# A change to a kernel

A Trainium2 kernel in raw Bass. Each change is traced through the code before it is run; then its result is given, and at the end why.

## The inputs

From the reference program:

~~~python
kernel_name = 'mk_seq_preln_d2_jaxref_r8_71c4a5'
~~~

The reference program's inputs, by name, type and shape:

~~~text
L0_attn_hidden_states: float32 [4, 512, 256]
L0_attn_W_in: float32 [4384, 256]
L0_attn_conv_w: float32 [2304, 4]
L0_attn_conv_b: float32 [2304]
L0_attn_dt_bias: float32 [32]
L0_attn_A_log: float32 [32]
L0_attn_D_param: float32 [32]
L0_attn_norm_w: float32 [2048]
L0_attn_W_out: float32 [256, 2048]
L0_ffn_w1: float32 [704, 256]
L0_ffn_w2: float32 [704, 256]
L0_ffn_w3: float32 [256, 704]
L1_attn_W_qkv: float32 [256, 768]
L1_attn_W_o: float32 [256, 256]
L1_ffn_gate_w: float32 [64, 256]
L1_ffn_e_bias: float32 [64]
L1_ffn_w1: float32 [64, 128, 256]
L1_ffn_w2: float32 [64, 256, 128]
L1_ffn_shared_up_w: float32 [512, 256]
L1_ffn_shared_down_w: float32 [256, 512]
~~~

## The kernel

This version passes the check below. Parts that the changes do not touch are left out, as marked.

~~~python
from contextlib import ExitStack
import numpy as np
import concourse.bass as bass
from concourse import mybir
ALU = mybir.AluOpType
ACT = mybir.ActivationFunctionType
AX = mybir.AxisListType
F32 = mybir.dt.float32
F16 = mybir.dt.float16
BF16 = mybir.dt.bfloat16
U32 = mybir.dt.uint32
P = 128
B, L, D = 4, 512, 256
T = L // P
KD = D // P
NTOK = B * L
H, HP, N = 32, 64, 128
INTER = H * HP
TAPS = 4
XS, BC, CC, DTC = INTER, 2 * INTER, 2 * INTER + N, 2 * INTER + 2 * N
PROJ = DTC + H
CT = (INTER + 2 * N) // P
G = 4
GH = H // G
GF = INTER // G
GK = GF // P
UNITS = T * G
FF = 704
FT = (FF + P - 1) // P
AH, AD = 16, 16
MROWS, BROWS = 3, 12
QPARTS, KPARTS = (0, 0, 1, 1, 0, 2), (0, 1, 0, 1, 2, 0)
ROWS = BROWS + len(QPARTS) * AD
AV = 2 * AD
AQ = 4
AGROUPS = [(t, q) for half in range(2) for t in range(T) for q in range(half * 2, half * 2 + 2)]
AUNITS = [(g, t, q * AQ + h, T // (t + 1) or 1) for g, (t, q) in enumerate(AGROUPS)
          for h in range(0, AQ, T // (t + 1) or 1)]
E, TOPK, NG, TKG, CAP = 64, 6, 8, 4, 64
EG = E // NG
SCALE = 2.5
SH = 512
ST = SH // P
XW = D + E + 1
PAIRS = E // 2
SUMS = 4
CONSTS = dict(ident=P, upto=P, after=P, before=P, ones=P, iota8=NG, iota64=E, slot0=E, noslot=T * 8, sum0=2,
              tokid=NTOK // P, empty=1, eps=1)
PARAMS = dict(convw=CT * TAPS, convb=CT, dtb=H, alog=H, dpar=H, normw=INTER // P, gw=KD * E, ebias=E)
EPS = 1e-5
BIG = 1e30
class Signal:
    def __init__(self, sem, step, per_trip, start):
        self.sem, self.step, self.per_trip, self.start = sem, step, per_trip, start
        self.count = self.most = 0
    def inc(self, instruction):
        self.count += 1
        self.most = max(self.most, self.count)
        instruction.then_inc(self.sem, self.step)
    def new_trip(self):
        self.count = 0
    def free_at_first(self, engine):
        for _ in range(self.start):
            engine.drain().then_inc(self.sem, self.step)
    def upto(self, k, b=None):
        value = (self.start + k) * self.step
        return value if b is None else b * (self.per_trip * self.step) + value
def build(nc, a, per_trip):
    with ExitStack() as ctx:
        signals = {}
        def sb(name, shape, dt=F32):
            return ctx.enter_context(nc.sbuf_tensor(name, shape, dt))
        def signal(name, step=1, start=0):
            s = Signal(ctx.enter_context(nc.semaphore(name)), step, per_trip.get(name, 0), start)
            signals[name] = s
            return s
        pb = [ctx.enter_context(nc.psum_tensor(f"bank{i}", [P, 512], F32)) for i in range(8)]
        xslot = nc.dram_tensor("xslot", (1 + E * CAP + T * TOPK * P, XW), F32).ap()
        acc = nc.dram_tensor("acc", (SUMS * (NTOK + CAP), D), F32).ap()
        win = sb("win", [P, KD, PROJ])
        wout = sb("wout", [P, INTER // P, D])
        small = {}
        for group, fields in (("consts", CONSTS), ("params", PARAMS)):
# ... lines 84 to 93 left out
        after = small["after"]
        before = small["before"]
        slot0 = small["slot0"]
        noslot = small["noslot"]
        sum0 = small["sum0"]
# ... lines 99 to 114 left out
        rms = sb("rms", [P, T])
        warm_out = sb("warm_out", [1, 16])
        rstd = sb("rstd", [P, T])
        pool_a = sb("pool_a", [P, T * INTER])
        pool_b = sb("pool_b", [P, T * INTER])
        pool_c = sb("pool_c", [P, 8192])
        xtok = pool_a[:, :].rearrange("p (t f) -> p t f", t=T)
        sz = pool_b[:, :].rearrange("p (t f) -> p t f", t=T)
        def carve(buf, at, n, dt=F32):
            ap = buf[:, at:at + n]
            return ap if dt == F32 else ap.bitcast(dt)
# ... lines 126 to 133 left out
        BT = sb("BT", [P, L])
# ... lines 135 to 143 left out
        S = sb("S", [P, INTER])
# ... lines 145 to 199 left out
        hs = carve(pool_b, 1024, ST * L).rearrange("p (f n) -> p f n", f=ST)
        nos = carve(pool_c, 5760, 32)
        slots = sb("slots", [P, T, 8], U32)
        WB = 8
        w1m = [carve(pool_a, i * 512, 512).rearrange("p (e k i) -> p e k i", e=2, k=KD) for i in range(WB)]
        w2m = [carve(pool_a, 4096 + i * 512, 512).rearrange("p (e n) -> p e n", e=2) for i in range(WB)]
        xd = [carve(pool_b, i * XW, XW) for i in range(WB)]
        xdT = [carve(pool_b, 2592 + i * 256, 256).rearrange("p (k s) -> p k s", k=KD) for i in range(2)]
        hr = [carve(pool_b, 3104 + i * P, P) for i in range(2)]
        hq = [carve(pool_b, 3360 + i * P, P) for i in range(2)]
        ys = [carve(pool_b, 3616 + i * D, D) for i in range(WB)]
        target = [sb(f"target{i}", [P, 1], U32) for i in range(WB)]
# ... lines 212 to 224 left out
        rows_done = signal("rows_done")
# ... lines 226 to 251 left out
        scattered = signal("scattered", 16)
        wm_loaded = [signal(f"wm_loaded{i}", 16) for i in range(WB)]
        xd_loaded = [signal(f"xd_loaded{i}", 16) for i in range(WB)]
        xdT_mm, xdT_ready, h_mm, hr_ready, hq_ready, y_mm, ys_ready, target_ready = (
            signal(n) for n in ("xdT_mm", "xdT_ready", "h_mm", "hr_ready", "hq_ready", "y_mm", "ys_ready", "target_ready"))
        added = [signal(f"added{i}", 16) for i in range(2)]
# ... lines 258 to 261 left out
        n_stage = {n: 0 for n in stage}
        def settle(eng):
            eng.sem_inc(settled.sem, 1)
        def stage_end(name, eng, b):
            n_stage[name] += 1
            settle(eng)
            stage[name].inc(eng.drain())
            for other in stage:
                if other != name:
                    eng.wait_ge(stage[other].sem, stage[other].upto(n_stage[name], b))
        attention_steps, ready = [], 0
        of_group = [[n for n, u in enumerate(AUNITS) if u[0] == g] for g in range(len(AGROUPS))]
# ... lines 274 to 286 left out
        attention_steps += [("values", len(AUNITS) - 2), ("values", len(AUNITS) - 1)]
        for g in range(len(AGROUPS)):
            i = attention_steps.index(("values", of_group[g][-1]))
            attention_steps.insert(min(i + 3, len(attention_steps)), ("turn", g))
        i = attention_steps.index(("rows", len(AGROUPS) - 1))
        attention_steps.insert(i + 3, ("turn outputs", 0))
        attention_steps.insert(i + 6, ("project", 0))
        attention_steps += [("turn outputs", 1), ("project", 1)]
        of_pair_done = [max(g for g, (t, _) in enumerate(AGROUPS) if t // 2 == p) + 1 for p in range(2)]
        down_bank = (0, 6, 7, 1)
        NEXT = 4
        def tile_count(n, t):
            return T * (n - 1) + t + 1
        def pair_count(n, p):
            return 2 * (n - 1) + p + 1
        def norm_out(n):
            return {1: pob, 3: xrow}.get(n, xn)
        def norm_in(n):
            return xnext if n in (0, NEXT) else xb
        def rounds(eng, body):
            body(0, True, False)
            with eng.Fori(1, PAIRS // WB - 1) as r:
                body(r, False, False)
            body(PAIRS // WB - 1, False, True)
        def earliest(r, i):
            return i < 2 and isinstance(r, int) and r == 0
        def load_sums(eng, g, half):
            for j in range(2):
                eng.wait_ge(added[j].sem, 16 * PAIRS // 2)
            for q in range(2 * half, 2 * half + 2):
                r0 = q * (NTOK + CAP) + g * L
                sums_loaded[g].inc(eng.dma_start(part_sum[g][q].rearrange("p (t d) -> p t d", t=T),
                                                     acc[r0:r0 + L, :].rearrange("(t p) d -> p t d", p=P)))
# ... lines 320 to 328 left out
        def _(sp):
            def rows_of(x, b):
                return x.rearrange("b (t p) d -> b p t d", p=P)[bass.ds(b, 1)].rearrange("b p t d -> p (b t) d")
            xnext_loaded.inc(sp.dma_start(xnext, rows_of(a["x"], 0)))
            for name in ("consts", "params"):
                w_small_loaded.inc(sp.dma_start(small[name][:, :], a[name]))
            for dst, src in ffn_loads:
                w_ffn_loaded.inc(sp.dma_start(dst, src))
            for lo, hi in ((INTER, PROJ), (0, INTER)):
                w_in_loaded[lo == 0].inc(sp.dma_start(win[:, :, lo:hi], a["win"][:, :, lo:hi]))
            w_out_loaded.inc(sp.dma_start(wout[:, :, :], a["wout"]))
            def row(b, following):
                sp.wait_ge(stored.sem, b * 16)
                x_loaded.inc(sp.dma_start(xb[:, :, :], rows_of(a["x"], b)))
                sp.wait_ge(ln_xn.sem, ln_xn.upto(tile_count(1, T - 1), b))
                for dst, src in row_loads:
                    late_loaded.inc(sp.dma_start(dst, src))
                for half in range(2):
                    sp.wait_ge(part3.sem, part3.upto(2 * half + 2, b))
                    for i, (qp, kp) in enumerate(zip(QPARTS, KPARTS)):
                        r0, kp = BROWS + i * AD, kp + 3
                        stacked[half].inc(sp.dma_start(qks[r0:r0 + AD, half * 8:half * 8 + 8],
                                                       parts[half][:, qp:kp + 1:kp - qp, :]))
                sp.wait_ge(wo_mm.sem, wo_mm.upto(2, b))
                xnext_loaded.inc(sp.dma_start(xnext, rows_of(a["x"], following)))
            for s in signals.values():
                s.new_trip()
            with sp.Fori(0, B - 1) as b:
                row(b, b + 1)
            for s in signals.values():
                s.new_trip()
            row(B - 1, 0)
            w1v = a["w1m"].rearrange("(h q) p k i -> q p h (k i)", h=2)
            w2v = a["w2m"].rearrange("(h q) i n -> q i h n", h=2)
            xv = xslot[1:1 + E * CAP, :].rearrange("(h q s) w -> q h s w", h=2, s=CAP)
            def fetch(r, first, last):
                for i in range(WB):
                    n = r * WB + i
                    if not first:
                        sp.wait_ge(y_mm.sem, n - WB + 1)
                    wm_loaded[i].inc(sp.dma_start(w1m[i].rearrange("p e k i -> p e (k i)"),
                                                  w1v[bass.ds(n, 1)].rearrange("q p h w -> p (q h) w")))
                    wm_loaded[i].inc(sp.dma_start(w2m[i], w2v[bass.ds(n, 1)].rearrange("q i h n -> i (q h) n")))
                    if not first:
                        sp.wait_ge(ys_ready.sem, n - WB + 1)
                        sp.wait_ge(target_ready.sem, n - WB + 1)
                        xd_loaded[i].inc(sp.dma_start(xd[i], xv[bass.ds(n, 1)].rearrange("q h s w -> (q h) s w")))
                if first:
                    sp.wait_ge(scattered.sem, 16 * T * TOPK * B)
                    sp.wait_ge(rows_done.sem, B)
                    for i in range(WB):
                        xd_loaded[i].inc(sp.dma_start(xd[i], xv[bass.ds(i, 1)].rearrange("q h s w -> (q h) s w")))
            rounds(sp, fetch)
            for g in range(B):
                load_sums(sp, g, 0)
            for g in range(B):
                sp.wait_ge(final_sum.sem, g + 1)
                out_stored.inc(sp.dma_start(a["out"][g].rearrange("(t p) d -> p t d", p=P),
                                            part_sum[g][0].rearrange("p (t d) -> p t d", t=T)))
            sp.wait_ge(out_stored.sem, 16 * B)
        @block.scalar
        def _(act):
            sa = nc.scalar
            act.wait_ge(w_small_loaded.sem, 32)
            pro_act.inc(sa.activation(expA[:, :], expA[:, :], ACT.Exp))
            act.wait_ge(w_ffn_loaded.sem, 16 * len(ffn_loads))
            for i in range(3):
                last = sa.activation(pool_b[:, i * 1536:(i + 1) * 1536], wf[i], ACT.Abs, accum_out=absum[:, i:i + 1])
            pro_act.inc(last)
            b = None
            def at(s, k):
                act.wait_ge(s.sem, s.upto(k, b))
            def warm(func):
                warmed.append(func)
                sa.activation(warm_out[0:1, len(warmed) - 1:len(warmed)], eps[0:1, 0:1], func)
            warmed = []
            def norm_T(n):
                for i in range(2):
                    at(ln_T, pair_count(n, i))
                    ln_done.inc(sa.activation(xnT[:, :, i * 2 * P:(i + 1) * 2 * P], pb[i][:, :].rearrange("p (k n) -> p k n", k=KD), ACT.Copy))
# ... lines 409 to 411 left out
            with act.Fori(0, B) as b:
# ... lines 413 to 418 left out
                def decay_terms(u):
                    c, g = u // G, u % G
                    if u >= 2:
                        at(seg_mm, 2 * (u - 1))
                    for h in range(GH):
                        hh_ = g * GH + h
                        last = sa.activation(rA[u % 2][:, h, :], upto_[:, :], ACT.Copy, scale=a_[:, c, hh_:hh_ + 1])
                    rA_ready.inc(last)
                for j in range(CT + 2):
# ... lines 428 to 445 left out
                    if j in (10, 12):
                        if j == 10:
                            at(a_ready, 1)
                            act.wait_ge(pro_pool.sem, 6)
                        decay_terms((j - 10) // 2)
                    if j == 2:
# ... lines 452 to 460 left out
                def decays(u):
                    if u >= 2:
                        at(yd_mm, u - 1)
                    for half in range(2):
                        at(seg_mm, 2 * u + half + 1)
                        L_ready.inc(sa.activation(Lx[u % 2][:, half * 4:half * 4 + 4, :],
                                                  pb[half][:, :].rearrange("p (h i) -> p h i", h=4), ACT.Exp))
# ... lines 468 to 541 left out
                stored.inc(act.dma_start(acc[0:NTOK, :].rearrange("(b t p) w -> b p t w", p=P, t=T)[bass.ds(b, 1)]
                                         .rearrange("b p t w -> p (b t) w"), xb[:, :, :]))
                stage_end("act", act, b)
            def relu(r, i):
                act.wait_ge(h_mm.sem, r * WB + (i + 1))
                if not earliest(r, i):
                    act.wait_ge(hq_ready.sem, r * WB + (i - 1))
                hr_ready.inc(sa.activation(hr[i % 2], pb[2 + i % 2][:, 0:P], ACT.Relu))
            def gated(r, first, last):
                for i in range(WB):
                    n = r * WB + i
                    if not last or i + 1 < WB:
                        relu(r, i + 1)
                    act.wait_ge(y_mm.sem, n + 1)
                    if not first:
                        act.wait_ge(added[i % 2].sem, r * (WB * 8) + (i // 2 - 1) * 16)
                    for h in range(2):
                        gate = xd[i][h * CAP:(h + 1) * CAP, bass.ds(n + (D + h * PAIRS), 1)]
                        ins = sa.activation(ys[i][h * CAP:(h + 1) * CAP, :], pb[4 + i % 2][h * CAP:(h + 1) * CAP, 0:D],
                                            ACT.Copy, scale=gate)
                    ys_ready.inc(ins)
            relu(0, 0)
            rounds(act, gated)
            for g in range(B):
                load_sums(act, g, 1)
        @block.tensor
        def _(pe):
            mm = nc.tensor.matmul
            def transpose(out, in_, size=P):
                return nc.tensor.transpose(out, in_, ident[0:size, 0:size])
            pe.wait_ge(w_small_loaded.sem, 32)
            pe.wait_ge(pro_act.sem, 2)
            pro_pe.inc(mm(pb[7][:, 0:3], ones[:, :], absum, start=True, stop=True))
            pe.wait_ge(pro_dve.sem, 1)
            b = None
            def at(s, k):
                pe.wait_ge(s.sem, s.upto(k, b))
            def norm_T(n):
                for t in range(T):
                    at(ln_xn, tile_count(n, t))
                    for k in range(KD):
                        last = transpose(pb[t // 2][:, (2 * k + t % 2) * P:(2 * k + t % 2 + 1) * P], norm_out(n)[:, t, k * P:(k + 1) * P])
                    if t % 2:
                        ln_T.inc(last)
                at(ln_done, pair_count(n, 1))
            norm_T(0)
            for s in signals.values():
                s.new_trip()
            pe.wait_ge(w_in_loaded[0].sem, 16)
            with pe.Fori(0, B) as b:
                for t in range(T):
# ... lines 593 to 596 left out
                for j in range(CT + 1):
# ... lines 598 to 604 left out
                    if 2 <= j < CT:
                        m = j - 2
                        if m == 0:
                            pe.wait_ge(w_in_loaded[1].sem, 16)
                        if m >= 2:
                            at(gate_done, m - 1)
# ... lines 611 to 631 left out
                def segment_sums(u):
                    at(rA_ready, u + 1)
                    for half in range(2):
                        if u >= 1:
                            at(L_ready, 2 * (u - 1) + half + 1)
                        seg_mm.inc(mm(pb[half][:, :], after[:, :], rA[u % 2][:, half * 4:half * 4 + 4, :].rearrange("p h i -> p (h i)"),
                                      start=True, stop=True))
                def products_bc(c):
                    if c >= 1:
                        at(cbm_ready, c)
                    cb_mm.inc(mm(pb[7][:, 0:P], BT[:, c * P:(c + 1) * P], CTm[:, c * P:(c + 1) * P], start=True, stop=True))
                def out_part(w):
                    c, g = w // G, w % G
                    at(gTs_ready, w + 1)
                    if g == 0 and c >= 1:
                        at(po_read, c)
                    for k in range(GK):
                        last = mm(pb[6][:, 0:D], gTs[w % 2][:, k, :], wout[:, g * GK + k, :],
                                  start=(g == 0 and k == 0), stop=(g == G - 1 and k == GK - 1))
                    out_mm.inc(last)
# ... lines 652 to 739 left out
                def maxima_rows(g):
                    at(mp_done, g + 1)
                    if g == 0:
                        at(v_done, 2)
                    else:
                        at(mrow_done, g)
                    for i in range(AQ):
                        last = mm(pb[7][0:MROWS, i * P:(i + 1) * P], mparts[g % 2][:, i, :], identb[:, :], start=True, stop=True)
                    mT_mm.inc(last)
# ... lines 749 to 762 left out
                def weighted_values(n):
                    g, t, h0, nh = AUNITS[n]
                    at(exp_done, n + 1)
                    if g >= 2:
                        at(o_done, g - 1)
                    for i in range(nh):
                        r0 = (h0 + i) % AQ * AV
                        for kb in range(t + 1):
                            last = mm(pb[4 + g % 2][r0:r0 + AV, 0:P], vt[:, kb, h0 + i, :],
                                      pT[n % 3][:, (i * (t + 1) + kb) * P:(i * (t + 1) + kb + 1) * P], start=(kb == 0), stop=(kb == t))
                    pv_mm.inc(last)
                def turn_outputs(p):
                    at(o_done, of_pair_done[p])
                    at(mrow_done, len(AGROUPS))
                    for k in range(KD):
                        for i in range(2):
                            last = transpose(pb[7][:, (2 * k + i) * P:(2 * k + i + 1) * P], yat[:, 2 * p + i, k * P:(k + 1) * P])
                    yT_mm.inc(last)
                def project(p):
                    at(yT_done, p + 1)
                    for i in range(2):
                        t = 2 * p + i
                        for k in range(KD):
                            last = mm(pb[t][:, 0:D], yT[:, k, t * P:(t + 1) * P], wo[:, k, :], start=(k == 0), stop=(k == KD - 1))
                    wo_mm.inc(last)
                def turn(g):
                    at(oT_done, g + 1)
                    o_mm.inc(transpose(pb[4 + g % 2][:, P:2 * P], oT[g % 2]))
# ... lines 791 to 831 left out
                sd_mm.inc(last)
                norm_T(NEXT)
                stage_end("pe", pe, b)
            def turn_tokens(r, i):
                pe.wait_ge(xd_loaded[i % WB].sem, (r + i // WB) * 16 + 16)
                if not earliest(r, i):
                    pe.wait_ge(xdT_ready.sem, r * WB + (i - 1))
                for k in range(KD):
                    last = transpose(pb[i % 2][:, k * P:(k + 1) * P], xd[i % WB][:, k * P:(k + 1) * P])
                xdT_mm.inc(last)
            def hidden(r, i):
                pe.wait_ge(wm_loaded[i % WB].sem, (r + i // WB) * 32 + 32)
                pe.wait_ge(xdT_ready.sem, r * WB + (i + 1))
                if not earliest(r, i):
                    pe.wait_ge(hq_ready.sem, r * WB + (i - 1))
                for e in range(2):
                    for k in range(KD):
                        last = mm(pb[2 + i % 2][:, e * CAP:(e + 1) * CAP], w1m[i % WB][:, e, k, :], xdT[i % 2][:, k, e * CAP:(e + 1) * CAP],
                                  start=(k == 0), stop=(k == KD - 1))
                h_mm.inc(last)
            def products(r, first, last_):
                for i in range(WB):
                    if not last_ or i + 2 < WB:
                        turn_tokens(r, i + 2)
                    if not last_ or i + 1 < WB:
                        hidden(r, i + 1)
                    pe.wait_ge(hq_ready.sem, r * WB + (i + 1))
                    if i >= 2 or not first:
                        pe.wait_ge(ys_ready.sem, r * WB + (i - 1))
                    for e in range(2):
                        last = mm(pb[4 + i % 2][e * CAP:(e + 1) * CAP, 0:D], hq[i % 2][:, e * CAP:(e + 1) * CAP], w2m[i][:, e, :],
                                  start=True, stop=True)
                    y_mm.inc(last)
            turn_tokens(0, 0)
            turn_tokens(0, 1)
            hidden(0, 0)
            rounds(pe, products)
        @block.vector
        def _(dve):
            v = nc.vector
            dve.wait_ge(w_ffn_loaded.sem, 16 * len(ffn_loads))
            dve.wait_ge(w_small_loaded.sem, 32)
            v.memset(cum[:, 0, :], 0.0)
# ... lines 875 to 886 left out
            def at(s, k):
                dve.wait_ge(s.sem, s.upto(k, b))
            def link(ins):
                dstep.inc(ins)
                at(dstep, dstep.count - (dstep.start if b is None else 0))
            def norm(n, make=None):
                for t in range(T + 1):
                    if t < T:
                        if make is not None:
                            make(t)
                        norm_stats(n, t)
                    if t >= 1:
                        norm_apply(n, t - 1)
            def norm_stats(n, t):
                link(v.bn_stats(stats[:, t, :], norm_in(n)[:, t, :]))
                settle(dve)
                ln_stats.inc(v.bn_aggr(mv[:, t, :], stats[:, t, :]))
            def norm_apply(n, t):
                at(ln_rstd, tile_count(n, t))
                ln_xn.inc(v.tensor_scalar(norm_out(n)[:, t, 0:D], norm_in(n)[:, t, :], mv[:, t, 0:1], rstd[:, t:t + 1], ALU.subtract, ALU.mult))
# ... lines 907 to 911 left out
                def heads(x, c, n=GH, width=HP):
                    return x.unsqueeze(2).to_broadcast([P, n, width])
# ... lines 914 to 935 left out
                def decay_products(u):
                    c, g = u // G, u % G
                    if g == 0:
                        at(cb_mm, c + 1)
                        if u >= 1:
                            at(M_ready, u)
                        cbm_ready.inc(v.tensor_tensor(cbm[:, :], pb[7][:, 0:P], upto_[:, :], ALU.mult))
                        at(cbm_ready, c + 1)
                    at(L_ready, 2 * u + 2)
                    M_ready.inc(v.tensor_tensor(Lx[u % 2], Lx[u % 2], cbm[:, :].unsqueeze(1).to_broadcast([P, GH, P]), ALU.mult))
# ... lines 946 to 1003 left out
                def add_ffn(t):
                    at(down_mm, t + 1)
                    link(v.tensor_tensor(xb[:, t, :], pb[down_bank[t]][:, 0:D], xb[:, t, :], ALU.add))
# ... lines 1007 to 1020 left out
                def values_norm(g):
                    t, q = AGROUPS[g]
                    at(o_mm, g + 1)
                    sums = pb[4 + g % 2][:, P:2 * P].rearrange("p (h w) -> p h w", h=AQ)
                    if g >= 1:
                        at(o_done, g)
                    link(v.reciprocal(rsums[:, :], sums[:, :, AD]))
                    o_done.inc(v.tensor_tensor(yat[:, t, q * AQ * AD:(q + 1) * AQ * AD].rearrange("p (h w) -> p h w", h=AQ),
                                               sums[:, :, 0:AD], heads(rsums[:, :], t, AQ, AD), ALU.mult))
# ... lines 1030 to 1038 left out
                def add_attention(t):
                    at(wo_mm, t // 2 + 1)
                    link(v.tensor_tensor(xb[:, t, :], pb[t][:, 0:D], xb[:, t, :], ALU.add))
# ... lines 1042 to 1117 left out
                stage_end("dve", dve, b)
                settle(dve)
                rows_done.inc(dve.drain())
            def take_tokens(r, i):
                dve.wait_ge(xdT_mm.sem, r * WB + (i + 1))
                if not earliest(r, i):
                    dve.wait_ge(h_mm.sem, r * WB + (i - 1))
                xdT_ready.inc(v.tensor_copy(xdT[i % 2].rearrange("p k s -> p (k s)"), pb[i % 2][:, 0:KD * P]))
            def square(r, i):
                dve.wait_ge(hr_ready.sem, r * WB + (i + 1))
                if not earliest(r, i):
                    dve.wait_ge(y_mm.sem, r * WB + (i - 1))
                hq_ready.inc(v.tensor_tensor(hq[i % 2], hr[i % 2], hr[i % 2], ALU.mult))
            def ahead(r, first, last_):
                for i in range(WB):
                    if not last_ or i + 2 < WB:
                        take_tokens(r, i + 2)
                    if not last_ or i + 1 < WB:
                        square(r, i + 1)
                    dve.wait_ge(xd_loaded[i].sem, r * 16 + 16)
                    if not first:
                        dve.wait_ge(added[i % 2].sem, r * (WB * 8) + (i // 2 - 1) * 16)
                    target_ready.inc(v.tensor_tensor(target[i][:, :], xd[i][:, XW - 1:XW], sum0[:, i % 2:i % 2 + 1], ALU.add))
            take_tokens(0, 0)
            take_tokens(0, 1)
            square(0, 0)
            rounds(dve, ahead)
            for g in range(B):
                s0, s1, s2, _ = part_sum[g]
                dve.wait_ge(sums_loaded[g].sem, 16 * SUMS)
# ... lines 1148 to 1152 left out
        def _(pool):
            p = nc.gpsimd
            pool.wait_ge(pro_dve.sem, 3)
            b = None
            def at(s, k):
                pool.wait_ge(s.sem, s.upto(k, b))
            def power_half(out, in_, scale, t, done):
                settle(pool)
                pstep.inc(p.tensor_scalar(vare[:, t:t + 1], in_, scale, EPS, ALU.mult, ALU.add))
                at(pstep, pstep.count - (pstep.start if b is None else 0))
                settle(pool)
                done.inc(p.tensor_tensor(out, vare[:, t:t + 1], power[:, 0:1], ALU.pow))
                at(done, done.count - (done.start if b is None else 0))
            def norm_rstd(n, tiles=range(T)):
                for t in tiles:
                    at(ln_stats, tile_count(n, t))
                    power_half(rstd[:, t:t + 1], mv[:, t, 1:2], 1.0, t, ln_rstd)
# ... lines 1170 to 1172 left out
            for i in range(3):
                p.tensor_scalar(low, wf[i], nthr[:, i:i + 1], None, ALU.is_lt)
                pro_pool.inc(p.tensor_scalar(wf[i], wf[i], thr[:, i:i + 1], None, ALU.is_gt))
                k += 1
                pool.wait_ge(pro_pool.sem, k)
                pro_pool.inc(p.tensor_tensor(wt[i], wf[i], low, ALU.subtract))
                k += 1
                pool.wait_ge(pro_pool.sem, k)
            rows = SUMS * (NTOK + CAP) - NTOK
            pool.wait_ge(x_loaded.sem, 16)
            empty_stored.inc(pool.dma_start(xslot[1:1 + E * CAP, :].rearrange("(k p) w -> p k w", p=P),
                                            xrow[:, 0:1, :].to_broadcast([P, E * CAP // P, XW])))
            empty_stored.inc(pool.dma_start(acc[NTOK:NTOK + rows, :].rearrange("(k p) w -> p k w", p=P),
                                            xrow[:, 0:1, 0:D].to_broadcast([P, rows // P, D])))
            pool.wait_ge(w_out_loaded.sem, 16)
            for kk in range(INTER // P):
                p.tensor_scalar(wout[:, kk, :], wout[:, kk, :], normw[:, kk:kk + 1], None, ALU.mult)
            for s in signals.values():
                s.new_trip()
            with pool.Fori(0, B) as b:
                def heads(x):
                    return x.unsqueeze(2).to_broadcast([P, GH, HP])
                def by_head(x):
                    return x.rearrange("p (h w) -> p h w", h=GH)
# ... lines 1197 to 1256 left out
                at(w_ready, 1)
                pool.wait_ge(empty_stored.sem, 32)
                settle(pool)
                for t in range(T):
# ... lines 1261 to 1263 left out
                for other in stage:
                    if other != "pool":
                        pool.wait_ge(stage[other].sem, stage[other].upto(1, b))
            def add_outputs(r, first, last):
                for i in range(WB):
                    n = r * WB + i
                    pool.wait_ge(target_ready.sem, n + 1)
                    pool.wait_ge(ys_ready.sem, n + 1)
                    if i >= 2 or not first:
                        pool.wait_ge(added[i % 2].sem, r * (WB * 8) + i // 2 * 16)
                    settle(pool)
                    added[i % 2].inc(p.indirect_dma_start(acc, bass.IndirectOffsetOnAxis(ap=target[i][:, :], axis=0), ys[i], None,
                                                          compute_op=ALU.add))
            pool.wait_ge(stored.sem, 16 * B)
            rounds(pool, add_outputs)
            for g in range(B):
                pool.wait_ge(sums_loaded[g].sem, 16 * SUMS)
                pair_sum.inc(p.tensor_tensor(part_sum[g][2], part_sum[g][2], part_sum[g][3], ALU.add))
        return {n: s.most for n, s in signals.items()}
# ... lines 1283 to 1287 left out
    def parts(v):
        out = []
        for _ in range(3):
            bits = np.ascontiguousarray(v).view(np.uint32)
            out.append(((bits + 0x7FFF + (bits >> 16 & 1)) & 0xFFFF0000).astype(np.uint32).view(np.float32))
            v = v - out[-1]
        return out
# ... lines 1295 to 1300 left out
    rows = (np.stack([qrows, krows], 2).reshape(BROWS, -1).view(np.uint32) >> 16).astype(np.uint16)
# ... lines 1302 to 1313 left out
    return dict(rows=c["rows"], masks=np.concatenate([mask, mask.T], 1), consts=np.concatenate([c[n] for n in CONSTS], 1))
def layouts(i):
    def tiles(w):
        return np.ascontiguousarray(w.reshape(-1, P, w.shape[1]).transpose(1, 0, 2))
    def by_place(w):
        return np.ascontiguousarray(w.reshape(D, 2, AH // 2, AD).transpose(0, 1, 3, 2)).reshape(D, D)
    def padded(w, rows, cols):
        out = np.zeros((rows, cols), np.float32)
        out[:w.shape[0], :w.shape[1]] = w
        return out
    def rep(v):
        return np.ascontiguousarray(np.broadcast_to(v, (P, len(v))))
# ... lines 1326 to 1338 left out
        w1m=np.ascontiguousarray(i["L1_ffn_w1"].reshape(E, P, KD, P).transpose(0, 3, 2, 1)),
        w2m=np.ascontiguousarray(i["L1_ffn_w2"].transpose(0, 2, 1)))
    out["params"] = np.concatenate([out.pop(n).reshape(P, -1) for n in PARAMS], 1)
    return out
def kernel(**inputs):
# ... lines 1344 to 1346 left out
    def program(per_trip):
        nc = bacc.Bacc("TRN2", target_bir_lowering=False, num_devices=1)
        aps = {n: nc.dram_tensor(f"in_{n}", x.shape, F32, kind="ExternalInput").ap() for n, x in arrays.items()}
        aps["out"] = nc.dram_tensor("out", (B, L, D), F32, kind="ExternalOutput").ap()
        return nc, build(nc, aps, per_trip)
# ... lines 1352 to 1357 left out
~~~

## The check

Each version is built for the chip and then run in the instruction-level simulator with its race detector on. The run must end, and the outputs must be finite and agree with the reference within bounds. A version can fail by a data race, a semaphore race, a deadlock, NaN or inf, wrong values, a read of memory that it has not written, or a refusal by the build. The simulator fills memory that was never written with NaN and refuses most reads of bytes that still belong to an earlier tile. The race detector takes semaphore waits and drains, with what follows from them, as order. Queue order serves between TensorE's matmuls and transposes, except in the row-tile case below; on another engine it does not order a compute instruction's write after an earlier compute instruction's read, whatever the distance. It also counts as data races, when nothing orders them, two engines on one PSUM bank and 32-partition quadrant, reads included; two matmuls from different row tiles of one tiling mode into one bank and quadrant; and two Pool instructions in which different Q7 cores both read or both write the same 16 partitions, the cores being counted from each operand's start partition. A wait on an engine's compute instruction covers its earlier compute instructions. Most reads of SBUF or PSUM bytes last written under another tensor's name are refused, padding included.

## Change 1, to the kernel above

~~~diff
--- before.py
+++ after.py
@@ -77,7 +77,8 @@
         pb = [ctx.enter_context(nc.psum_tensor(f"bank{i}", [P, 512], F32)) for i in range(8)]
         xslot = nc.dram_tensor("xslot", (1 + E * CAP + T * TOPK * P, XW), F32).ap()
         acc = nc.dram_tensor("acc", (SUMS * (NTOK + CAP), D), F32).ap()
-        win = sb("win", [P, KD, PROJ])
+        joint = sb("joint", [P, KD * PROJ + T * INTER])
+        win = joint[:, 0:KD * PROJ].rearrange("p (k n) -> p k n", k=KD)
         wout = sb("wout", [P, INTER // P, D])
         small = {}
         for group, fields in (("consts", CONSTS), ("params", PARAMS)):
@@ -115,7 +116,7 @@
         rms = sb("rms", [P, T])
         warm_out = sb("warm_out", [1, 16])
         rstd = sb("rstd", [P, T])
-        pool_a = sb("pool_a", [P, T * INTER])
+        pool_a = joint[:, KD * PROJ:KD * PROJ + T * INTER]
         pool_b = sb("pool_b", [P, T * INTER])
         pool_c = sb("pool_c", [P, 8192])
         xtok = pool_a[:, :].rearrange("p (t f) -> p t f", t=T)
@@ -200,9 +201,13 @@
         hs = carve(pool_b, 1024, ST * L).rearrange("p (f n) -> p f n", f=ST)
         nos = carve(pool_c, 5760, 32)
         slots = sb("slots", [P, T, 8], U32)
+        TRIP = 16
         WB = 8
-        w1m = [carve(pool_a, i * 512, 512).rearrange("p (e k i) -> p e k i", e=2, k=KD) for i in range(WB)]
-        w2m = [carve(pool_a, 4096 + i * 512, 512).rearrange("p (e n) -> p e n", e=2) for i in range(WB)]
+        W1, W2 = 2 * KD * P, 2 * D
+        def weights_at(r, i):
+            return (r % 2) * (KD * PROJ) + i * (W1 + W2)
+        w1m = [joint[:, c:c + W1].rearrange("p (e k i) -> p e k i", e=2, k=KD) for c in (weights_at(i // WB, i % WB) for i in range(TRIP))]
+        w2m = [joint[:, c + W1:c + W1 + W2].rearrange("p (e n) -> p e n", e=2) for c in (weights_at(i // WB, i % WB) for i in range(TRIP))]
         xd = [carve(pool_b, i * XW, XW) for i in range(WB)]
         xdT = [carve(pool_b, 2592 + i * 256, 256).rearrange("p (k s) -> p k s", k=KD) for i in range(2)]
         hr = [carve(pool_b, 3104 + i * P, P) for i in range(2)]
@@ -287,10 +292,10 @@
         attention_steps += [("values", len(AUNITS) - 2), ("values", len(AUNITS) - 1)]
         for g in range(len(AGROUPS)):
             i = attention_steps.index(("values", of_group[g][-1]))
-            attention_steps.insert(min(i + 3, len(attention_steps)), ("turn", g))
+            attention_steps.insert(min(i + 7, len(attention_steps)), ("turn", g))
         i = attention_steps.index(("rows", len(AGROUPS) - 1))
-        attention_steps.insert(i + 3, ("turn outputs", 0))
-        attention_steps.insert(i + 6, ("project", 0))
+        attention_steps.insert(i + 5, ("turn outputs", 0))
+        attention_steps.insert(i + 8, ("project", 0))
         attention_steps += [("turn outputs", 1), ("project", 1)]
         of_pair_done = [max(g for g, (t, _) in enumerate(AGROUPS) if t // 2 == p) + 1 for p in range(2)]
         down_bank = (0, 6, 7, 1)
@@ -303,13 +308,13 @@
             return {1: pob, 3: xrow}.get(n, xn)
         def norm_in(n):
             return xnext if n in (0, NEXT) else xb
-        def rounds(eng, body):
-            body(0, True, False)
-            with eng.Fori(1, PAIRS // WB - 1) as r:
-                body(r, False, False)
-            body(PAIRS // WB - 1, False, True)
-        def earliest(r, i):
-            return i < 2 and isinstance(r, int) and r == 0
+        def trips(eng, body):
+            with eng.Fori(0, PAIRS // TRIP) as q:
+                body(q)
+        def pair_count_of(q, i, ago=0):
+            return q * TRIP + max(i - ago + 1, 0)
+        def added_count(q, i, ago):
+            return (q * (TRIP // 2) + max((i - ago) // 2 + 1, 0)) * 16
         def load_sums(eng, g, half):
             for j in range(2):
                 eng.wait_ge(added[j].sem, 16 * PAIRS // 2)
@@ -337,12 +342,26 @@
             for lo, hi in ((INTER, PROJ), (0, INTER)):
                 w_in_loaded[lo == 0].inc(sp.dma_start(win[:, :, lo:hi], a["win"][:, :, lo:hi]))
             w_out_loaded.inc(sp.dma_start(wout[:, :, :], a["wout"]))
-            def row(b, following):
+            w1v = a["w1m"].rearrange("(h q) p k i -> q p h (k i)", h=2)
+            w2v = a["w2m"].rearrange("(h q) i n -> q i h n", h=2)
+            xv = xslot[1:1 + E * CAP, :].rearrange("(h q s) w -> q h s w", h=2, s=CAP)
+            def load_weights(r, i):
+                n, at_w = r * WB + i, weights_at(r, i)
+                wm_loaded[i].inc(sp.dma_start(joint[:, bass.ds(at_w, W1)].rearrange("p (e w) -> p e w", e=2),
+                                              w1v[bass.ds(n, 1)].rearrange("q p h w -> p (q h) w")))
+                wm_loaded[i].inc(sp.dma_start(joint[:, bass.ds(at_w + W1, W2)].rearrange("p (e w) -> p e w", e=2),
+                                              w2v[bass.ds(n, 1)].rearrange("q i h n -> i (q h) n")))
+            def load_tokens(r, i):
+                xd_loaded[i].inc(sp.dma_start(xd[i], xv[bass.ds(r * WB + i, 1)].rearrange("q h s w -> (q h) s w")))
+            def row(b, following, last=False):
                 sp.wait_ge(stored.sem, b * 16)
                 x_loaded.inc(sp.dma_start(xb[:, :, :], rows_of(a["x"], b)))
                 sp.wait_ge(ln_xn.sem, ln_xn.upto(tile_count(1, T - 1), b))
                 for dst, src in row_loads:
                     late_loaded.inc(sp.dma_start(dst, src))
+                if last:
+                    for i in range(WB):
+                        load_weights(0, i)
                 for half in range(2):
                     sp.wait_ge(part3.sem, part3.upto(2 * half + 2, b))
                     for i, (qp, kp) in enumerate(zip(QPARTS, KPARTS)):
@@ -357,28 +376,26 @@
                 row(b, b + 1)
             for s in signals.values():
                 s.new_trip()
-            row(B - 1, 0)
-            w1v = a["w1m"].rearrange("(h q) p k i -> q p h (k i)", h=2)
-            w2v = a["w2m"].rearrange("(h q) i n -> q i h n", h=2)
-            xv = xslot[1:1 + E * CAP, :].rearrange("(h q s) w -> q h s w", h=2, s=CAP)
-            def fetch(r, first, last):
+            row(B - 1, 0, True)
+            for i in range(WB):
+                sp.wait_ge(wm_loaded[i].sem, 32)
+                load_weights(1, i)
+            sp.wait_ge(scattered.sem, 16 * T * TOPK * B)
+            sp.wait_ge(rows_done.sem, B)
+            for i in range(WB):
+                load_tokens(0, i)
+            def fetch(r, last):
                 for i in range(WB):
                     n = r * WB + i
-                    if not first:
-                        sp.wait_ge(y_mm.sem, n - WB + 1)
-                    wm_loaded[i].inc(sp.dma_start(w1m[i].rearrange("p e k i -> p e (k i)"),
-                                                  w1v[bass.ds(n, 1)].rearrange("q p h w -> p (q h) w")))
-                    wm_loaded[i].inc(sp.dma_start(w2m[i], w2v[bass.ds(n, 1)].rearrange("q i h n -> i (q h) n")))
-                    if not first:
-                        sp.wait_ge(ys_ready.sem, n - WB + 1)
-                        sp.wait_ge(target_ready.sem, n - WB + 1)
-                        xd_loaded[i].inc(sp.dma_start(xd[i], xv[bass.ds(n, 1)].rearrange("q h s w -> (q h) s w")))
-                if first:
-                    sp.wait_ge(scattered.sem, 16 * T * TOPK * B)
-                    sp.wait_ge(rows_done.sem, B)
-                    for i in range(WB):
-                        xd_loaded[i].inc(sp.dma_start(xd[i], xv[bass.ds(i, 1)].rearrange("q h s w -> (q h) s w")))
-            rounds(sp, fetch)
+                    sp.wait_ge(ys_ready.sem, n - WB + 1)
+                    sp.wait_ge(target_ready.sem, n - WB + 1)
+                    load_tokens(r, i)
+                    if not last:
+                        sp.wait_ge(wm_loaded[i].sem, r * 32 + 32)
+                        load_weights(r + 1, i)
+            with sp.Fori(1, PAIRS // WB - 1) as r:
+                fetch(r, False)
+            fetch(PAIRS // WB - 1, True)
             for g in range(B):
                 load_sums(sp, g, 0)
             for g in range(B):
@@ -542,26 +559,24 @@
                 stored.inc(act.dma_start(acc[0:NTOK, :].rearrange("(b t p) w -> b p t w", p=P, t=T)[bass.ds(b, 1)]
                                          .rearrange("b p t w -> p (b t) w"), xb[:, :, :]))
                 stage_end("act", act, b)
-            def relu(r, i):
-                act.wait_ge(h_mm.sem, r * WB + (i + 1))
-                if not earliest(r, i):
-                    act.wait_ge(hq_ready.sem, r * WB + (i - 1))
+            def relu(q, i):
+                act.wait_ge(h_mm.sem, pair_count_of(q, i))
+                act.wait_ge(hq_ready.sem, pair_count_of(q, i, 2))
                 hr_ready.inc(sa.activation(hr[i % 2], pb[2 + i % 2][:, 0:P], ACT.Relu))
-            def gated(r, first, last):
-                for i in range(WB):
-                    n = r * WB + i
-                    if not last or i + 1 < WB:
-                        relu(r, i + 1)
-                    act.wait_ge(y_mm.sem, n + 1)
-                    if not first:
-                        act.wait_ge(added[i % 2].sem, r * (WB * 8) + (i // 2 - 1) * 16)
-                    for h in range(2):
-                        gate = xd[i][h * CAP:(h + 1) * CAP, bass.ds(n + (D + h * PAIRS), 1)]
-                        ins = sa.activation(ys[i][h * CAP:(h + 1) * CAP, :], pb[4 + i % 2][h * CAP:(h + 1) * CAP, 0:D],
-                                            ACT.Copy, scale=gate)
-                    ys_ready.inc(ins)
-            relu(0, 0)
-            rounds(act, gated)
+            def gated(q):
+                for i in range(-1, TRIP):
+                    if i + 1 < TRIP:
+                        relu(q, i + 1)
+                    if i >= 0:
+                        act.wait_ge(y_mm.sem, pair_count_of(q, i))
+                        act.wait_ge(added[i % 2].sem, added_count(q, i, WB))
+                        y = ys[i % WB]
+                        for h in range(2):
+                            rows = slice(h * CAP, (h + 1) * CAP)
+                            gate = xd[i % WB][rows, bass.ds(q * TRIP + (D + h * PAIRS + i), 1)]
+                            ins = sa.activation(y[rows, :], pb[4 + i % 2][rows, 0:D], ACT.Copy, scale=gate)
+                        ys_ready.inc(ins)
+            trips(act, gated)
             for g in range(B):
                 load_sums(act, g, 1)
         @block.tensor
@@ -832,40 +847,35 @@
                 sd_mm.inc(last)
                 norm_T(NEXT)
                 stage_end("pe", pe, b)
-            def turn_tokens(r, i):
-                pe.wait_ge(xd_loaded[i % WB].sem, (r + i // WB) * 16 + 16)
-                if not earliest(r, i):
-                    pe.wait_ge(xdT_ready.sem, r * WB + (i - 1))
+            def turn_tokens(q, i):
+                pe.wait_ge(xd_loaded[i % WB].sem, q * (TRIP // WB * 16) + (i // WB + 1) * 16)
+                pe.wait_ge(xdT_ready.sem, pair_count_of(q, i, 2))
                 for k in range(KD):
                     last = transpose(pb[i % 2][:, k * P:(k + 1) * P], xd[i % WB][:, k * P:(k + 1) * P])
                 xdT_mm.inc(last)
-            def hidden(r, i):
-                pe.wait_ge(wm_loaded[i % WB].sem, (r + i // WB) * 32 + 32)
-                pe.wait_ge(xdT_ready.sem, r * WB + (i + 1))
-                if not earliest(r, i):
-                    pe.wait_ge(hq_ready.sem, r * WB + (i - 1))
+            def hidden(q, i):
+                pe.wait_ge(wm_loaded[i % WB].sem, q * (TRIP // WB * 32) + (i // WB + 1) * 32)
+                pe.wait_ge(xdT_ready.sem, pair_count_of(q, i))
+                pe.wait_ge(hr_ready.sem, pair_count_of(q, i, 2))
                 for e in range(2):
                     for k in range(KD):
-                        last = mm(pb[2 + i % 2][:, e * CAP:(e + 1) * CAP], w1m[i % WB][:, e, k, :], xdT[i % 2][:, k, e * CAP:(e + 1) * CAP],
+                        last = mm(pb[2 + i % 2][:, e * CAP:(e + 1) * CAP], w1m[i][:, e, k, :], xdT[i % 2][:, k, e * CAP:(e + 1) * CAP],
                                   start=(k == 0), stop=(k == KD - 1))
                 h_mm.inc(last)
-            def products(r, first, last_):
-                for i in range(WB):
-                    if not last_ or i + 2 < WB:
-                        turn_tokens(r, i + 2)
-                    if not last_ or i + 1 < WB:
-                        hidden(r, i + 1)
-                    pe.wait_ge(hq_ready.sem, r * WB + (i + 1))
-                    if i >= 2 or not first:
-                        pe.wait_ge(ys_ready.sem, r * WB + (i - 1))
-                    for e in range(2):
-                        last = mm(pb[4 + i % 2][e * CAP:(e + 1) * CAP, 0:D], hq[i % 2][:, e * CAP:(e + 1) * CAP], w2m[i][:, e, :],
-                                  start=True, stop=True)
-                    y_mm.inc(last)
-            turn_tokens(0, 0)
-            turn_tokens(0, 1)
-            hidden(0, 0)
-            rounds(pe, products)
+            def products(q):
+                for i in range(-2, TRIP):
+                    if i + 2 < TRIP:
+                        turn_tokens(q, i + 2)
+                    if 0 <= i + 1 < TRIP:
+                        hidden(q, i + 1)
+                    if i >= 0:
+                        pe.wait_ge(hq_ready.sem, pair_count_of(q, i))
+                        pe.wait_ge(ys_ready.sem, pair_count_of(q, i, 2))
+                        for e in range(2):
+                            last = mm(pb[4 + i % 2][e * CAP:(e + 1) * CAP, 0:D], hq[i % 2][:, e * CAP:(e + 1) * CAP], w2m[i][:, e, :],
+                                      start=True, stop=True)
+                        y_mm.inc(last)
+            trips(pe, products)
         @block.vector
         def _(dve):
             v = nc.vector
@@ -1118,30 +1128,27 @@
                 stage_end("dve", dve, b)
                 settle(dve)
                 rows_done.inc(dve.drain())
-            def take_tokens(r, i):
-                dve.wait_ge(xdT_mm.sem, r * WB + (i + 1))
-                if not earliest(r, i):
-                    dve.wait_ge(h_mm.sem, r * WB + (i - 1))
+            def take_tokens(q, i):
+                dve.wait_ge(xdT_mm.sem, pair_count_of(q, i))
+                dve.wait_ge(h_mm.sem, pair_count_of(q, i, 2))
                 xdT_ready.inc(v.tensor_copy(xdT[i % 2].rearrange("p k s -> p (k s)"), pb[i % 2][:, 0:KD * P]))
-            def square(r, i):
-                dve.wait_ge(hr_ready.sem, r * WB + (i + 1))
-                if not earliest(r, i):
-                    dve.wait_ge(y_mm.sem, r * WB + (i - 1))
+            def square(q, i):
+                dve.wait_ge(hr_ready.sem, pair_count_of(q, i))
+                dve.wait_ge(y_mm.sem, pair_count_of(q, i, 2))
                 hq_ready.inc(v.tensor_tensor(hq[i % 2], hr[i % 2], hr[i % 2], ALU.mult))
-            def ahead(r, first, last_):
-                for i in range(WB):
-                    if not last_ or i + 2 < WB:
-                        take_tokens(r, i + 2)
-                    if not last_ or i + 1 < WB:
-                        square(r, i + 1)
-                    dve.wait_ge(xd_loaded[i].sem, r * 16 + 16)
-                    if not first:
-                        dve.wait_ge(added[i % 2].sem, r * (WB * 8) + (i // 2 - 1) * 16)
-                    target_ready.inc(v.tensor_tensor(target[i][:, :], xd[i][:, XW - 1:XW], sum0[:, i % 2:i % 2 + 1], ALU.add))
-            take_tokens(0, 0)
-            take_tokens(0, 1)
-            square(0, 0)
-            rounds(dve, ahead)
+            def targets(q, i):
+                dve.wait_ge(xd_loaded[i % WB].sem, q * (TRIP // WB * 16) + (i // WB + 1) * 16)
+                dve.wait_ge(added[i % 2].sem, added_count(q, i, WB))
+                target_ready.inc(v.tensor_tensor(target[i % WB][:, :], xd[i % WB][:, XW - 1:XW], sum0[:, i % 2:i % 2 + 1], ALU.add))
+            def ahead(q):
+                for i in range(-2, TRIP):
+                    if i + 2 < TRIP:
+                        take_tokens(q, i + 2)
+                    if 0 <= i + 1 < TRIP:
+                        square(q, i + 1)
+                    if i >= 0:
+                        targets(q, i)
+            trips(dve, ahead)
             for g in range(B):
                 s0, s1, s2, _ = part_sum[g]
                 dve.wait_ge(sums_loaded[g].sem, 16 * SUMS)
@@ -1264,18 +1271,16 @@
                 for other in stage:
                     if other != "pool":
                         pool.wait_ge(stage[other].sem, stage[other].upto(1, b))
-            def add_outputs(r, first, last):
-                for i in range(WB):
-                    n = r * WB + i
-                    pool.wait_ge(target_ready.sem, n + 1)
-                    pool.wait_ge(ys_ready.sem, n + 1)
-                    if i >= 2 or not first:
-                        pool.wait_ge(added[i % 2].sem, r * (WB * 8) + i // 2 * 16)
+            def add_outputs(q):
+                for i in range(TRIP):
+                    pool.wait_ge(target_ready.sem, pair_count_of(q, i))
+                    pool.wait_ge(ys_ready.sem, pair_count_of(q, i))
+                    pool.wait_ge(added[i % 2].sem, added_count(q, i, 2))
                     settle(pool)
-                    added[i % 2].inc(p.indirect_dma_start(acc, bass.IndirectOffsetOnAxis(ap=target[i][:, :], axis=0), ys[i], None,
+                    added[i % 2].inc(p.indirect_dma_start(acc, bass.IndirectOffsetOnAxis(ap=target[i % WB][:, :], axis=0), ys[i % WB], None,
                                                           compute_op=ALU.add))
             pool.wait_ge(stored.sem, 16 * B)
-            rounds(pool, add_outputs)
+            trips(pool, add_outputs)
             for g in range(B):
                 pool.wait_ge(sums_loaded[g].sem, 16 * SUMS)
                 pair_sum.inc(p.tensor_tensor(part_sum[g][2], part_sum[g][2], part_sum[g][3], ALU.add))
~~~

### Trace

**Step 1. Hunks in order.**
- `joint` [128, 8768 + 8192] replaces `win` and `pool_a`, which become views of it.
- `w1m` and `w2m` grow to 16 views placed by `weights_at`.
- `attention_steps`: the "turn" offset goes 3→7, "turn outputs" 3→5, "project" 6→8.
- `rounds`/`earliest` become `trips`, `pair_count_of` and `added_count`.
- SP: round 0 weights load inside the last row, round 1 after it, and later rounds in `fetch`.
- ACT, PE, DVE and Pool: expert bodies are rewritten as 2 trips of 16 pairs. `hidden` waits on `hr_ready` instead of `hq_ready`.

**Step 2. Space and views.** PROJ = 4096 + 256 + 32 = 4384, so KD*PROJ = 8768. T*INTER = 8192. The total of 16960 fp32 equals the two old tensors, so there is no growth. W1 = W2 = 512. Parity 0 covers columns 0..8191, inside `win` (0..8767). Parity 1 covers 8768..16959, exactly `pool_a`. Both are now one tensor name, and every expert weight byte is DMA-written before it is read.

**Step 3. Is `win` free when round 0 loads?** `if last: ... load_weights(0, i)` follows `sp.wait_ge(ln_xn.sem, ln_xn.upto(tile_count(1, T - 1), b))` with b = 3, that is, 4 tiles of norm 1. Input projection uses the norm prepared ahead (0, later NEXT = 4). Norm 1 normalises `xb` after the output projection, whose `out_mm` comes later on PE than the projection. A wait on a PE instruction covers earlier PE instructions, so the `win` reads are behind it. No further trip reads `win`. The exact DVE line adding `out_mm` is left out, but `row_loads` sits behind the same wait.

**Step 4. Is `pool_a` free when round 1 loads?** The loads follow `row(B - 1, 0, True)`, which ends on `sp.wait_ge(wo_mm.sem, wo_mm.upto(2, b))`. Projection 1 waits on `yT_done` 2, which follows `turn_outputs(1)` and its `o_done` 16; all attention groups are consumed. Round 0 formerly wrote the same 8192 columns after that same wait, and now one more wait, `wm_loaded[i] >= 32`, stands in front. The order is at least as strong.

**Step 5. Weight rotation.** Fori(1, 3) gives r = 1, 2, then `fetch(3, True)`.
- r = 1, i = 0: n = 8, `ys_ready >= 1`. Pair 0's ACT write waited `y_mm >= 1`, and both hidden and output matmuls of pair 0 precede that. Then `wm_loaded[0] >= 64` (rounds 0 and 1), and round 2 goes to column 0, pair 0's buffer.
- r = 2: n = 16, `ys_ready >= 9`, `wm_loaded >= 96`, and round 3 goes to parity 1, freed by pair 8.
- r = 3: tokens only.

PE waits q*64 + (i//8 + 1)*32: pair 0 needs 32, pair 8 needs 64, pair 16 needs 96, pair 24 needs 128. Two DMAs give 32 per round, and the next pair is issued only after the last landed, so no partial counts mix. This answers the Trainium skill's DMA page, which warns that in-flight DMAs sharing a semaphore can satisfy each other's count. `r % 2` in a loop expression depends on the builder and is not settled by any line.

**Step 6. Tokens.** `load_tokens(r, i)` waits for `ys_ready` and `target_ready` of pair n−8. ACT read the gate and DVE read the target column by then, and PE's transpose is earlier through `y_mm`. The first eight keep the `scattered` and `rows_done` waits. PE and DVE wait q*32 + (i//8 + 1)*16: 16, 32, 48, 64 by round, matching one DMA per round.

**Step 7. PE, ACT, DVE across trips.** `pair_count_of(q, i, 2)`: q = 0 gives 0, 0, 1 for i = 0, 1, 2; q = 1 gives 16, 16, 17, where 15, 16, 17 would suffice. The extra demand at i = 0 is only for work of trip 0, which stands before that of trip 1 on every engine, so no cycle.

Does `hidden` lose something by waiting for `hr_ready`? It overwrites `pb[2 + i % 2]`, whose only reader is the Relu that increments `hr_ready`. The `hr` buffer itself is guarded in `relu` by `hq_ready`, `hq` in `square` by `y_mm`, `xdT` in `take_tokens` by `h_mm`, and banks 4 and 5 by `ys_ready`. Each hazard has its line.

Start of a trip: PE issues turn 0, turn 1, hidden 0, turn 2, hidden 1, output 0. DVE issues take 0, take 1, square 0, take 2, square 1, target 0. ACT issues relu 0, relu 1, gate 0. Square 0 needs relu 0, which needs hidden 0, which needs take 0: satisfiable. At i = 15 nothing runs ahead; the next trip refills.

**Step 8. `added`.** `added_count(0, i, 8)` is 0 for i < 8, then 16 at i = 8 and 9, and 64 at 14. For q = 1, i = 0 it is 128, all eight of that parity from trip 0, and `target`/`ys` reuse is covered. Pool's `added_count(q, i, 2)`: 0, 0, 16 for i = 0, 1, 2; q = 1, i = 0 gives 128, the previous add of that parity. The final value is 256, which `load_sums` awaits. Accumulates into one sum stay serial.

**Step 9. Can the later turns block PE?** `weighted_values` of group g waits `at(o_done, g - 1)`, so turn(g−2) must stand before the first values of group g. Units per group are 1, 1, 2, 2, 4, 4, 4, 4, twice. Tight places: turn(0) before values 2, turn(7) (last unit 21) before values 23 of group 9, turn(8) (last unit 22) before values 24 of group 10. An insertion at i + 7 needs at least seven positions between those values entries. The list's builder is left out; the tail shows values lagging by two units. With scores, transposed scores and values per unit plus a rows entry per group, two units span about seven; with scores once per group it could be six, and PE would stop there. The printed lines do not decide it.

**Step 10. Turn outputs and project.** `of_pair_done[0]` is 12, so turn(11) must precede. Its last values entry is unit 27; rows(15) belongs near units 36 to 40, so it is well before. `mrow_done` 16 follows rows(15), now further ahead. Project 0 writes banks 0 and 1, two positions later than formerly; the score banks' use is left out. The list is shared outside the engine blocks, so engines that follow it move together.

**Step 11. Weighing.** The expert rewrite closes count by count. The riskiest new access, weights into `win` during the last row, is closed by the `ln_xn` wait. The remaining danger is a deadlock from the turn offset of 7, which rests on unseen list construction. No printed line produces a failure, so a pass is forecast, with deadlock the main alternative.

Verdict before the run: it passes the check (chance of passing: 69 in 100).

### Result

The version passed the check.

## Why change 1 passed

A near version failed with a semaphore race:

~~~text
SemaphoreRace: PE (I-4413) waits for semaphore $209 wm_loaded0 >= 64, which can be met by SP (I-162) (incremented it to 48), SP (I-163) (incremented it to 64) and also by SP (I-229) (incremented it to 80), SP (I-236) (incremented it to 96): on hardware the wait may pass after either.
~~~

From that version to this one:

~~~diff
--- before.py
+++ after.py
@@ -293,8 +293,8 @@
         for g in range(len(AGROUPS)):
             i = attention_steps.index(("values", of_group[g][-1]))
-            attention_steps.insert(min(i + 3, len(attention_steps)), ("turn", g))
+            attention_steps.insert(min(i + 7, len(attention_steps)), ("turn", g))
         i = attention_steps.index(("rows", len(AGROUPS) - 1))
-        attention_steps.insert(i + 3, ("turn outputs", 0))
-        attention_steps.insert(i + 6, ("project", 0))
+        attention_steps.insert(i + 5, ("turn outputs", 0))
+        attention_steps.insert(i + 8, ("project", 0))
         attention_steps += [("turn outputs", 1), ("project", 1)]
         of_pair_done = [max(g for g, (t, _) in enumerate(AGROUPS) if t // 2 == p) + 1 for p in range(2)]
@@ -392,4 +392,5 @@
                     load_tokens(r, i)
                     if not last:
+                        sp.wait_ge(wm_loaded[i].sem, r * 32 + 32)
                         load_weights(r + 1, i)
             with sp.Fori(1, PAIRS // WB - 1) as r:
~~~

The easiest place to break is the per-slot count in `wm_loaded[i]`, because weights are now fetched two rounds ahead. `load_weights` raises it by 32 per round. PE waits for 32, 64, 96 and 128 in rounds 0 to 3.

In `fetch(r, last)` the wait `ys_ready >= n - WB + 1` proves only that the pair of round r-1 has finished, hence that its own weights landed. For r = 1, i = 0 it is `ys_ready >= 1`. It says nothing of round 1's load of slot 0, which may be in flight when `load_weights(2, 0)` is issued.

The near version issued it so. Its message says PE's wait for `wm_loaded0 >= 64` can be met by I-162 and I-163 (to 48 and 64) and also by I-229 and I-236 (to 80 and 96): likely the round 1 and round 2 loads of slot 0.

Here `sp.wait_ge(wm_loaded[i].sem, r * 32 + 32)` demands 64 first, so no later increment can fill the count. The rule is the message's. The Trainium skill's DMA page gives the same hazard for two in-flight DMAs sharing a semaphore.

The kernel before the change ran one round ahead: `y_mm >= n - WB + 1` came after `hidden` of that slot's previous load, so that load had landed.

On a chip. No chip run of this version is shown, and a pass in the simulator leaves that open.

The trace in hindsight. The forecast was right. Step 5 decided it: it put `wm_loaded[0] >= 64` before round 2's load and saw that "no partial counts mix"; such mixing is the fault of the near version.

Steps 3 and 4 rested partly on left-out DVE lines and on unseen uses of `pool_a`. Steps 9 and 10 rested on the left-out list builder, and the place given for rows(15) was a guess. The run settles in the simulator that `r % 2` in the loop offset builds and addresses correctly, and that PE does not stop in step 9's tight places.

To carry over. When a prefetch is moved from one round ahead to two on one semaphore per slot, check that the issuer waits, directly or through the consumer's wait for that load, for the slot's previous load to land. A consumer's progress on an older round no longer proves it.
